# A change to a kernel

A Trainium2 kernel in raw Bass. Each change is traced through the code before it is run; then its result is given, and at the end why.

## The inputs

From the reference program:

~~~python
kernel_name = 'mk_seq_preln_d2_jaxref_r8_099da6'
~~~

The reference program's inputs, by name, type and shape:

~~~text
L0_attn_u: float32 [1, 2048, 128]
L0_attn_W_in: float32 [1064, 128]
L0_attn_conv_w: float32 [288, 1, 4]
L0_attn_conv_b: float32 [288]
L0_attn_dt_bias: float32 [8]
L0_attn_A_log: float32 [8]
L0_attn_D_param: float32 [8]
L0_attn_ln_gamma: float32 [256]
L0_attn_ln_beta: float32 [256]
L0_attn_W_gate: float32 [256, 256]
L0_attn_b_gate: float32 [256]
L0_attn_W_out: float32 [128, 512]
L0_ffn_ln1_w: float32 [128]
L0_ffn_ln1_b: float32 [128]
L0_ffn_ln2_w: float32 [128]
L0_ffn_ln2_b: float32 [128]
L0_ffn_Wqkv: float32 [128, 384]
L0_ffn_bqkv: float32 [384]
L0_ffn_Wo: float32 [128, 128]
L0_ffn_bo: float32 [128]
L0_ffn_gate_W: float32 [128, 8]
L0_ffn_fc1_w: float32 [8, 512, 128]
L0_ffn_fc1_b: float32 [8, 512]
L0_ffn_fc2_w: float32 [8, 128, 512]
L0_ffn_fc2_b: float32 [8, 128]
L1_attn_in_proj_w: float32 [128, 512]
L1_attn_in_proj_b: float32 [512]
L1_attn_conv_w: float32 [256, 1, 4]
L1_attn_conv_b: float32 [256]
L1_attn_x_proj_w: float32 [256, 288]
L1_attn_x_proj_b: float32 [288]
L1_attn_dt_proj_w: float32 [16, 256]
L1_attn_dt_proj_b: float32 [256]
L1_attn_D: float32 [256]
L1_attn_out_proj_w: float32 [256, 128]
L1_attn_out_proj_b: float32 [128]
L1_ffn_w1_w: float32 [512, 128]
L1_ffn_w1_s: float32 [512]
L1_ffn_w2_w: float32 [512, 128]
L1_ffn_w2_s: float32 [512]
L1_ffn_h1_w: float32 [512, 512]
L1_ffn_h1_s: float32 [512]
L1_ffn_h2_w: float32 [512, 512]
L1_ffn_h2_s: float32 [512]
L1_ffn_w3_w: float32 [128, 512]
L1_ffn_w3_s: float32 [128]
~~~

## The kernel

This version passes the check below. Parts that the changes do not touch are left out, as marked.

~~~python
from contextlib import ExitStack
import concourse.bass as bass
from concourse import mybir
F32 = mybir.dt.float32
F32R = mybir.dt.float32r
BF16 = mybir.dt.bfloat16
ALU = mybir.AluOpType
ACT = mybir.ActivationFunctionType
AX = mybir.AxisListType
P = 128
T = 2048
D = 128
BLK = 512
NB = T // BLK
TPB = BLK // P
# ... lines 16 to 22 left out
FC = FF // P
# ... lines 24 to 32 left out
XA, XB, BREP, CREP, DTREP, Z0A, Z0B, X0A, X0B = range(9)
PJ_ORDER = (BREP, CREP, DTREP, Z0A, Z0B, X0A, X0B, XA, XB)
PJ_ACT = (BREP, CREP, DTREP, Z0A, Z0B)
_COLS = [
    ("conv0_w", 4 * CONV), ("conv0_b", 4), ("dt_bias", 1), ("a_log", 1), ("d0", 2), ("gamma", 2), ("beta", 2),
    ("b_gate", 2), ("ln1_w", 1), ("ln1_b", 1), ("ln2_w", 1), ("ln2_b", 1), ("bq", 1), ("bk", 1),
# ... lines 39 to 42 left out
COL = {}
_n = 0
for _name, _w in _COLS:
    COL[_name] = _n
    _n += _w
NCOL = _n
class Order:
    def __init__(self, eng, sem):
        self.eng, self.sem, self.n = eng, sem, 0
    def did(self, ins):
        ins.then_inc(self.sem, 1)
        self.n += 1
        return self.n
    def wait(self, n=None):
        self.eng.wait_ge(self.sem, self.n if n is None else n)
# ... lines 58 to 61 left out
    def bank(self, *name):
        return self.banks[self.at[name] % len(self.banks)]
# ... lines 64 to 68 left out
def build(nc, a):
# ... lines 70 to 76 left out
    def sb(name, shape, dt, at=None):
        size = 4 if dt in (F32, F32R) else 2
        for s in shape[1:]:
            size *= s
        size = (size + 31) // 32 * 32
        if at is None:
            at = free[0]
            free[0] += size
        t = nc.alloc_sbuf_tensor_at(name, shape, dt, offset=at + BASE)
        t_end[name] = at + size
        return t
    t_end = {}
    BASE = (nc.sbuf_base + 31) // 32 * 32
    with ctx:
        x_tok = sb("x_tok", [P, NT, D], F32)
        cols = sb("cols", [P, NCOL], F32)
        ident = sb("ident", [P, P], F32)
        identb = sb("identb", [P, P], BF16)
        maskneg = sb("maskneg", [P, P], BF16)
        headmask = sb("headmask", [P, H0, HD0], F32)
# ... lines 97 to 102 stand in the diff
        ln_rs = sb("ln_rs", [P, 2, TPB], F32)
        xn = sb("xn", [P, TPB, D], F32)
        xT = [sb("xT_hi", [D, BLK], F32R), sb("xT_lo", [D, BLK], F32R)]
        SHARED = free[0]
        inner = sb("inner", [P, NT, D], F32)
        I_END = free[0]
        VW = HA * (HDA + 1)
        KZ_BYTES, QA_BYTES, V_BYTES = HA * BLK * 2, HA // 2 * BLK * 2, (NT * VW + 32) * 4
        KZ = [[I_END + (NB * half + b) * KZ_BYTES // 2 for b in range(NB)] for half in range(2)]
        QA = [I_END + NB * KZ_BYTES + b * QA_BYTES for b in range(NB)]
        V_AT = QA[0] + NB * QA_BYTES
        P_AT = V_AT + V_BYTES
        free[0] = KZ[0][0]
        cacc = sb("cacc", [P, 2, BLK], F32)
        wk = sb("wk", [P, CONV, DI], F32)
        assert free[0] <= KZ[0][1]
        free[0] = KZ[0][1]
# ... lines 120 to 124 left out
        assert free[0] <= KZ[1][0]
        free[0] = KZ[1][0]
        convin = sb("convin", [P, 2, CONV - 1 + BLK], F32)
        free[0] = max(free[0], KZ[1][1])
        dt, cs, ecs, bdec = ([sb(f"{n}_even", [P, BLK], F32)] for n in ("dt", "cs", "ecs", "bdec"))
        free[0] = max(free[0], KZ[1][2])
        cs_bc = sb("cs_bc", [P, CS_SLOTS, H0, P], F32)
        xdt = sb("xdt", [P, 2, H0, HD0], F32)
        stmp = sb("stmp", [P, DI], F32)
        dt_tok = sb("dt_tok", [P, 2, H0], F32)
        ncs_tok = sb("ncs_tok", [P, 2, H0], F32)
        yst = sb("yst", [P, TPB, 6], F32)
        ymv = sb("ymv", [P, TPB, 2], F32)
        assert free[0] <= QA[0]
        free[0] = QA[0]
        w_raw = sb("w_raw", [P, 9 * P], F32)
        x0T = sb("x0T", [D, CONV - 1 + BLK], F32)
# ... lines 142 to 155 stand in the diff
        yn = sb("yn", [P, TPB, DI], F32)
        yg = sb("yg", [P, 2, BLK], F32)
        sg = sb("sg", [P, 2, BLK], F32)
        y2 = sb("y2", [P, 2, BLK], F32)
        tap_bc = sb("tap_bc", [P, CONV, DI], F32, at=t_end["y2"] - 4096)
        P_END = P_AT + 2 * 4 * 2 * BLK * 4
        assert free[0] <= P_END
        free[0] = P_END
        qk_parts = sb("qk_parts", [P, 2, 3, BLK], BF16)
        blank = sb("blank", [P, 2, BLK], BF16)
        free[0] = max(free[0], A_NEED)
        A_END = free[0]
        wqkv_raw = sb("wqkv_raw", [P, 3, P], F32)
        nx = sb("nx", [P, BLK], F32)
        pl_st = sb("pl_st", [P, TPB, 6], F32)
        pl_mv = sb("pl_mv", [P, TPB, 2], F32)
        pl_ve = sb("pl_ve", [P, 2, TPB], F32)
        pl_rs = sb("pl_rs", [P, 2, TPB], F32)
# ... lines 174 to 273 left out
        bank = [psum[:, i, :] for i in range(8)]
        s_pair = [psum[:, 0:2, :], psum[:, 2:4, :]]
        S = {n: sem(n) for n in """
            ln_var ln_rstd ln_turned ln_xn pj_act pj_dve xT_lo yn_done yg_done sg_done end_act x_mixed xT_hi
            pj_filled dec_done tok_dve turned m_done xs_ready e_done e_causal y_done state_done
            s_filled yt_filled yb_filled gate_filled out_filled conv_hist dt_done
            dt_lnd cs_done eb_done conv_done y2_done y_var y_rstd cs_saved nx_ready parts_rest
# ... lines 281 to 289 left out
            in_win in_taps wk_ready in_wg in_wo stored pool_order consts act_order a_ready dve_order consts_r
            """.split()}
        def C(name, j=0, w=1):
            return cols[:, COL[name] + j:COL[name] + j + w]
        def ln_stats_dve(o, dve, u, src, double=False, wait=True):
            for i in range(TPB):
                o.did(dve.bn_stats(ln_st[:, i, :], src[:, i, :]))
            o.wait()
            for i in range(TPB):
                o.did(dve.bn_aggr(ln_mv[:, i, :], ln_st[:, i, :]))
            o.wait()
            if double:
                o.did(dve.tensor_scalar(ln_ve[:, 1, :], ln_mv[:, :, 1], 1.0 + EPS, EPS * EPS, ALU.mult, ALU.add))
            dve.tensor_scalar(ln_ve[:, 0, :], ln_mv[:, :, 1], EPS, None, ALU.add).then_inc(S["ln_var"], 1)
            if wait:
                dve.wait_ge(S["ln_rstd"], u + 1)
        def ln_apply_dve(dve, u, src, dst, which):
            if u >= 1:
                dve.wait_ge(S["ln_turned"], u)
            for i in range(TPB):
                ins = dve.tensor_scalar(dst[:, i, :], src[:, i, :], ln_mv[:, i, 0:1], ln_rs[:, which, i:i + 1],
                                        ALU.subtract, ALU.mult)
# ... lines 312 to 337 left out
        def mixer_fills(what, b, n):
            return {("front", 0): [("x", b, 0)], ("front", 1): [("pj", b, j) for j in PJ_ORDER[0:2]],
                    ("front", 2): [("pj", b, j) for j in PJ_ORDER[2:7]], ("front", 3): [("pj", b, j) for j in PJ_ORDER[7:9]],
                    ("end", 0): [("yt", b, 0), ("yt", b, 1)], ("end", 1): [("yb", b, 0), ("yb", b, 1)],
                    ("end", 3): [("gate", b, 0), ("gate", b, 1)], ("end", 4): [("out", b, 0)],
                    ("end", 5): [("mix", b, 0)], ("prep", 1): [("px", b, 0)],
                    ("prep", 2): [("pq", b, 0), ("pk", b, 0), ("pv", b, 0)]}.get((what, n), [])
        def mixer_emptied(kind, b, j):
            if kind == "pj":
                return (S["pj_act"], 5 * b + PJ_ACT.index(j) + 1) if j in PJ_ACT else (S["xs_ready"], 4 * b + j + 3) if j <= XB \
                    else (S["pj_dve"], 2 * b + j - 6)
            return {"x": (S["xT_hi"], b + 1), "yt": (S["yn_done"], 2 * b + j + 1), "yb": (S["yg_done"], 2 * b + j + 1),
                    "gate": (S["sg_done"], 2 * b + j + 1), "out": (S["end_act"], b + 1),
                    "mix": (S["x_mixed"], b + 1), "px": (S["nx_ready"], b + 1), "pq": (S["qk_evac"], 2 * b + 1),
                    "pk": (S["qk_evac"], 2 * b + 2), "pv": (S["v_done"], b + 1)}[kind]
        ring = Fillings(bank[0:3] + bank[5:7], [name for n in range(5) for name in mixer_fills("front", 0, n)] +
                        [name for g in range(G_END) for part in mixer_parts(g) for name in mixer_fills(*part)], mixer_emptied)
        def front_pe(pe, b, part):
            if part == 0:
                ln_pe(pe, b, ring.take(pe, "x", b, 0))
            if part in (1, 2):
# ... lines 359 to 361 left out
                for j in PJ_ORDER[0:2] if part == 1 else PJ_ORDER[2:7]:
                    out = ring.take(pe, "pj", b, j)
                    pe.matmul(out[:, :], w_raw[:, j * P:(j + 1) * P], x0T[:, CONV - 1:], start=True, stop=True).then_inc(S["pj_filled"], 1)
            if part == 3:
                if b == 0:
                    pe.wait_ge(S["wk_ready"], CONV)
                for j in PJ_ORDER[7:9]:
                    out = ring.take(pe, "pj", b, j)
# ... lines 370 to 374 left out
        def chunk_front_pe(pe, g):
# ... lines 376 to 382 left out
            pe.transpose(turn_a[:, 2 * P:3 * P], bdec[b % 2][:, cc], ident[:, :]).then_inc(S["turned"], 1)
# ... lines 384 to 388 left out
            pe.matmul(turn_b[:, 2 * P:3 * P], xs[b % 2][0:NS0, 2, cc], xs[b % 2][0:NS0, 3, cc], start=True, stop=True).then_inc(S["turned"], 1)
# ... lines 390 to 406 left out
        def end_pe(pe, b, part):
            if part == 0:
                pe.wait_ge(S["y_done"], TPB * (b + 1))
                for pair in range(2):
                    out = ring.take(pe, "yt", b, pair)
# ... lines 412 to 416 left out
            elif part == 1:
                pe.wait_ge(S["yn_done"], 2 * b + 2)
                for half in range(2):
                    out = ring.take(pe, "yb", b, half)
# ... lines 421 to 423 left out
            elif part == 3:
                pe.wait_ge(S["yg_done"], 2 * b + 2)
                if b == 0:
                    pe.wait_ge(S["in_wg"], 16)
                for m in range(2):
                    out = ring.take(pe, "gate", b, m)
                    for k in range(2):
                        ins = pe.matmul(out[:, :], wg_raw[:, 2 * k + m, :], yg[:, k, :], start=(k == 0), stop=(k == 1))
                    ins.then_inc(S["gate_filled"], 1)
            elif part == 4:
                pe.wait_ge(S["pj_dve"], 2 * b + 2)
                pe.wait_ge(S["y2_done"], b + 1)
                out = ring.take(pe, "out", b, 0)
                for k in range(4):
                    src = skip[:, b % 3, k, :] if k < 2 else y2[:, k - 2, :]
                    ins = pe.matmul(out[:, :], wg_raw[:, 4 + k, :], src, start=(k == 0), stop=(k == 3))
                ins.then_inc(S["out_filled"], 1)
            elif part == 5:
                out = ring.take(pe, "mix", b, 0)
                pe.wait_ge(S["end_act"], b + 1)
                for i in range(TPB):
                    ins = pe.transpose(out[:, i * P:(i + 1) * P], dte[:, i * P:(i + 1) * P], ident[:, :])
                ins.then_inc(S["out_filled"], 1)
        def front_act(o, act, b, part):
            def pj(j):
                act.wait_ge(S["pj_filled"], 9 * b + PJ_ORDER.index(j) + 1)
                return ring.bank("pj", b, j)[:, :]
            if part == 0:
                act.wait_ge(S["ln_turned"], b + 1)
                if b == 0:
                    act.wait_ge(S["consts"], 1)
                    act.activation(x0T[:, 0:CONV - 1], one[:, 0:1].broadcast_to([P, CONV - 1]), ACT.Copy, scale=0.0)
                else:
                    act.wait_ge(S["pj_filled"], 9 * b)
                    act.wait_ge(S["xT_hi"], b)
                    o.did(act.activation(x0T[:, 0:CONV - 1], x0T[:, BLK:], ACT.Copy))
                    o.wait()
                act.activation(x0T[:, CONV - 1:], ring.bank("x", b, 0)[:, :], ACT.Copy).then_inc(S["xT_hi"], 1)
            elif part == 1:
                act.wait_ge(S["conv_hist"], b + 1)
# ... lines 464 to 484 stand in the diff
                act.wait_ge(S["cs_done"], b + 1)
                if b >= 1:
                    act.wait_ge(S["dec_done"], b)
                act.activation(ecs[b % 2][:, :], cs[b % 2][:, :], ACT.Exp)
                for c in range(TPB):
                    cc = slice(c * P, (c + 1) * P)
                    ins = act.activation(eb[:, cc], cs[b % 2][:, cc], ACT.Exp, scale=-1.0, bias=cs[b % 2][:, (c + 1) * P - 1:(c + 1) * P])
                ins.then_inc(S["eb_done"], 1)
                for n, j in enumerate((BREP, CREP)):
                    act.wait_ge(S["conv_done"], 2 * b + n + 1)
                    act.activation(xs[b % 2][:, j, :], cacc[:, n, :], ACT.Silu, bias=C("conv0_b", j)).then_inc(S["xs_ready"], 1)
                for j in (XA, XB):
                    act.activation(xs[b % 2][:, j, :], pj(j), ACT.Silu, bias=C("conv0_b", j)).then_inc(S["xs_ready"], 1)
        cs_rows = nc.dram_tensor("cs_rows", (NB, H0, BLK), F32, kind="Internal").ap()
        cs_in = [sem(f"cs_in{n}") for n in range(CS_SLOTS)]
        def cs_save_sp(sp, b):
# ... lines 501 to 514 left out
        def chunk_act(act, g):
# ... lines 516 to 519 left out
                act.wait_ge(S["m_done"], 2 * (g - 1))
            for h in range(H0):
                ins = act.activation(edec[:, s, h, :], cs_bc[:, g % CS_SLOTS, h, :], ACT.Exp, bias=ncs_tok[:, s, h:h + 1])
                if h % 4 == 3:
                    ins.then_inc(S["e_done"], 1)
        def chunk_pool(pool, g):
            for half in range(2):
                pool.wait_ge(S["e_done"], 2 * g + half + 1)
                tile = edec[:, g % 2, 4 * half:4 * half + 4, :]
                pool.affine_select(out=tile, in_=tile, compare_op=ALU.is_ge, fill=0.0, base=0,
                                   pattern=[[0, 4], [1, P]], channel_multiplier=-1).then_inc(S["e_causal"], 1)
        def end_act(act, b, part):
            if part == 1:
                if b >= 1:
                    act.wait_ge(S["y2_done"], b)
                for half in range(2):
                    act.wait_ge(S["yb_filled"], 2 * b + half + 1)
# ... lines 537 to 548 stand in the diff
            return dve.tensor_tensor(out, value, hi.bitcast(F32), ALU.subtract)
        conv0_at = {}
        def conv0_dve(o, dve, b, taps):
            for k in taps:
                for j in range(2):
                    w = C("conv0_w", CONV * (BREP + j) + k)
                    if k == 0:
                        dve.wait_ge(S["pj_act"], 5 * b + j + 1)
                        conv0_at[j] = o.did(dve.tensor_scalar(cacc[:, j, :], convin[:, j, 0:BLK], w, None, ALU.mult))
                        continue
                    o.wait(conv0_at[j])
                    ins = dve.scalar_tensor_tensor(cacc[:, j, :], convin[:, j, k:k + BLK], w, cacc[:, j, :], ALU.mult, ALU.add)
                    if k < CONV - 1:
                        conv0_at[j] = o.did(ins)
                    else:
                        ins.then_inc(S["conv_done"], 1)
        def front_early_dve(o, dve, b, part):
            if part == 0:
                src = x_tok[:, b * TPB:(b + 1) * TPB, :]
                ln_stats_dve(o, dve, b, src)
                ln_apply_dve(dve, b, src, xn, 0)
            elif part == 2:
                dve.wait_ge(S["conv_hist"], b + 1)
                if b >= 1:
# ... lines 573 to 581 stand in the diff
                    dve.wait_ge(S["cs_saved"], 16 * (b - 1))
                for c in range(TPB):
                    cc = slice(c * P, (c + 1) * P)
                    ins = dve.tensor_tensor_scan(cs[b % 2][:, cc], one[:, 0:1].broadcast_to([P, P]), dtA[:, cc], 0.0,
                                                 ALU.mult, ALU.add)
                ins.then_inc(S["cs_done"], 1)
                conv0_dve(o, dve, b, (2, 3))
        def front_late_dve(o, dve, b, part):
            if part == 0:
                if b == 0:
                    dve.memset(convin[:, :, 0:CONV - 1], 0.0).then_inc(S["conv_hist"], 1)
                else:
                    dve.tensor_copy(convin[:, :, 0:CONV - 1], convin[:, :, BLK:BLK + CONV - 1]).then_inc(S["conv_hist"], 1)
            elif part == 2:
                if b >= 3:
                    dve.wait_ge(S["out_filled"], 2 * (b - 3) + 1)
                for n in range(2):
                    dve.wait_ge(S["pj_filled"], 9 * b + PJ_ORDER.index(X0A) + n + 1)
                    dve.wait_ge(S["pj_act"], 5 * b + 4 + n)
                    dve.tensor_tensor(skip[:, b % 3, n, :], ring.bank("pj", b, X0A + n)[:, :], sz[:, n, :], ALU.mult).then_inc(S["pj_dve"], 1)
        def front_pool(o, pool, b, part):
            if part == 0:
                ln_pool(pool, b)
            elif part == 3:
                if b >= 2:
                    pool.wait_ge(S["state_done"], TPB * (b - 1) + 1)
                pool.wait_ge(S["xs_ready"], 4 * b + 2)
                pool.wait_ge(S["eb_done"], b + 1)
                o.did(pool.tensor_tensor(bdec[b % 2][:, :], xs[b % 2][:, 2, :], eb[:, :], ALU.mult))
                pool.tensor_tensor(cdec[b % 2][:, :], xs[b % 2][:, 3, :], ecs[b % 2][:, :], ALU.mult).then_inc(S["dec_done"], 1)
        def end_pool(o, pool, b, part):
# ... lines 613 to 623 stand in the diff
            if g >= 2:
                dve.wait_ge(S["s_filled"], g - 1)
            dve.tensor_copy(dt_tok[:, s, :], turn_a[:, 0:P:NS0]).then_inc(S["tok_dve"], 1)
            dve.tensor_scalar(ncs_tok[:, s, :], turn_a[:, P:2 * P:NS0], -1.0, None, ALU.mult).then_inc(S["tok_dve"], 1)
            dve.tensor_copy(bd_tok[:, s, :], turn_a[:, 2 * P:3 * P]).then_inc(S["tok_dve"], 1)
            dve.wait_ge(S["turned"], 2 * g + 2)
            dve.wait_ge(S["tok_dve"], 4 * g + 1)
            dve.tensor_tensor(xdt[:, s, :, :], turn_b[:, 0:2 * P].rearrange("p (h d) -> p h d", h=H0),
                              dt_tok[:, s, :].unsqueeze(2).broadcast_to([P, H0, HD0]), ALU.mult).then_inc(S["tok_dve"], 1)
        def chunk_mid_dve(dve, g):
            s = g % 2
            for half in range(2):
                hs = slice(4 * half, 4 * half + 4)
                dve.wait_ge(S["e_causal"], 2 * g + half + 1)
                dve.tensor_tensor(mdec[:, s, hs, :], edec[:, s, hs, :],
                                  turn_b[:, 2 * P:3 * P].unsqueeze(1).broadcast_to([P, 4, P]), ALU.mult).then_inc(S["m_done"], 1)
        def chunk_back_dve(o, dve, g):
# ... lines 641 to 645 left out
            for half in range(2):
                ins = dve.scalar_tensor_tensor(y_fm[b % 2][:, half, cc], xs[b % 2][:, half, cc], C("d0", half),
                                               ys_bank[:, half * P:(half + 1) * P], ALU.mult, ALU.add)
            dve.tensor_tensor(stmp[:, :], ys_bank[:, 2 * P:4 * P], headmask[:, :, :].rearrange("p h d -> p (h d)"),
                              ALU.mult).then_inc(S["y_done"], 1)
            dve.wait_ge(S["y_done"], g + 1)
            dve.scalar_tensor_tensor(state[:, (g + 1) % 2, :], state[:, g % 2, :], ecs[b % 2][:, (c + 1) * P - 1:(c + 1) * P],
                                     stmp[:, :], ALU.mult, ALU.add).then_inc(S["state_done"], 1)
        def end_early_dve(o, dve, b, part):
            if part != 1:
                return
            for i in range(TPB):
                dve.wait_ge(S["yt_filled"], 2 * b + i // 2 + 1)
                src = ring.bank("yt", b, i // 2)[:, (i % 2) * DI:(i % 2 + 1) * DI]
                o.did(dve.bn_stats(yst[:, i, :], src))
            o.wait()
            for i in range(TPB):
                o.did(dve.bn_aggr(ymv[:, i, :], yst[:, i, :]))
            o.wait()
            dve.tensor_scalar(ln_ve[:, 0, :], ymv[:, :, 1], EPS, None, ALU.add).then_inc(S["y_var"], 1)
            dve.wait_ge(S["y_rstd"], b + 1)
            if b >= 1:
                dve.wait_ge(S["yb_filled"], 2 * b)
            for i in range(TPB):
                src = ring.bank("yt", b, i // 2)[:, (i % 2) * DI:(i % 2 + 1) * DI]
                ins = dve.tensor_scalar(yn[:, i, :], src, ymv[:, i, 0:1], ln_rs[:, 0, i:i + 1], ALU.subtract, ALU.mult)
# ... lines 672 to 677 stand in the diff
                dve.tensor_tensor(xb, ring.bank("mix", b, 0)[:, :].rearrange("p (i d) -> p i d", i=TPB), xb,
                                  ALU.add).then_inc(S["x_mixed"], 1)
        SCALE = HDA ** -0.5
        part_dram = nc.dram_tensor("qk_part_rows", (2, 3, P, T), BF16, kind="Internal").ap()
        Q_ROWS, K_ROWS = (0, 0, 1, 1, 0, 2), (0, 1, 0, 1, 2, 0)
        M_ROW = len(Q_ROWS) * HDA
        m_loaded = [sem(f"m_loaded{n}") for n in range(4)]
        ITEMS = [(b, grp) for b in range(NB) for grp in range(4)]
        def units(k):
            b, grp = ITEMS[k]
            return [(b, 4 * grp + hh, i, c) for hh in range(4) for i in range(TPB) for c in range(b + 1)]
        unit_base = [0]
        for k in range(16):
            unit_base.append(unit_base[-1] + len(units(k)))
        def unit_share(k, step):
            steps = 2 * (ITEMS[k][0] + 1)
# ... lines 694 to 698 left out
        def prep_bank(kind, b):
            return fill_bank(kind, b) if b == NB - 1 else ring.bank(kind, b, 0)
        def prep_take(pe, kind, b):
            return take(pe, kind, b) if b == NB - 1 else ring.take(pe, kind, b, 0)
# ... lines 703 to 717 left out
        def prep_act(act, b, n):
            if n == 1:
# ... lines 720 to 722 left out
                act.activation(nx[:, :], prep_bank("px", b)[:, :], ACT.Identity, scale=C("ln1_w"), bias=C("ln1_b")).then_inc(S["nx_ready"], 1)
            elif n == 2:
                for j, (kind, bias) in enumerate((("pq", "bq"), ("pk", "bk"))):
# ... lines 726 to 729 left out
                    act.activation(qk_parts[:, j, 0, :], prep_bank(kind, b)[:, :], ACT.Identity, bias=C(bias))
                    act.activation(qk_f[:, j, :], prep_bank(kind, b)[:, :], ACT.Identity, bias=C(bias)).then_inc(S["qk_evac"], 1)
            elif n == 3:
                for j in range(2):
                    act.wait_ge(S["parts_rest"], 2 * b + j + 1)
                    act.activation(qk_parts[:, j, 1, :], qk_r[:, j, :], ACT.Copy).then_inc(S["parts_mid"], 1)
        def prep_pool(o, pool, b, n):
# ... lines 737 to 740 left out
            elif n == 1:
# ... lines 742 to 745 left out
                pool.tensor_tensor(ib, ib, bo[:, :].unsqueeze(1).broadcast_to([P, TPB, D]), ALU.add).then_inc(S["bo_added"], 1)
# ... lines 747 to 756 left out
        def prep_dve(o, dve, b, n):
            u = NB + b
            src = x_tok[:, b * TPB:(b + 1) * TPB, :]
            if n == 0:
# ... lines 761 to 763 left out
                o.wait()
                for i in range(TPB):
                    o.did(dve.bn_aggr(pl_mv[:, i, :], pl_st[:, i, :]))
                o.wait()
                o.did(dve.tensor_scalar(pl_ve[:, 1, :], pl_mv[:, :, 1], 1.0 + EPS, EPS * EPS, ALU.mult, ALU.add))
                dve.tensor_scalar(pl_ve[:, 0, :], pl_mv[:, :, 1], EPS, None, ALU.add).then_inc(S["ln_var"], 1)
            elif n == 1:
                dve.wait_ge(S["ln_rstd"], u + 1)
                dve.wait_ge(S["ln_turned"], u)
                for i in range(TPB):
                    ins = dve.tensor_scalar(xn[:, i, :], src[:, i, :], pl_mv[:, i, 0:1], pl_rs[:, 1, i:i + 1],
                                            ALU.subtract, ALU.mult)
                ins.then_inc(S["ln_xn"], 1)
                for i in range(TPB):
                    ins = dve.tensor_scalar(inner[:, b * TPB + i, :], src[:, i, :], pl_mv[:, i, 0:1], pl_rs[:, 0, i:i + 1],
                                            ALU.subtract, ALU.mult)
                ins.then_inc(S["inner_ready"], 1)
            elif n == 2:
# ... lines 782 to 786 left out
                dve.tensor_tensor(v_out, prep_bank("pv", b)[:, :].rearrange("p (i h e) -> p i h e", i=TPB, e=HDA),
                                  bv[:, :].rearrange("p (h e) -> p h e", e=HDA).unsqueeze(1).broadcast_to([P, TPB, HA, HDA]),
                                  ALU.add).then_inc(S["v_done"], 1)
# ... lines 790 to 821 left out
        def prep_sp(sp):
# ... lines 823 to 827 left out
            sp.wait_ge(S["pj_act"], 5 * NB)
# ... lines 829 to 837 left out
            sp.wait_ge(S["dt_done"], NB)
# ... lines 839 to 967 left out
        def mneg_dve(o, dve, k):
# ... lines 969 to 974 left out
            dve.tensor_scalar(mneg[:, k % 2, :], mneg[:, k % 2, :], -1.0, None, ALU.mult).then_inc(S["mneg_done"], 1)
# ... lines 976 to 1019 left out
        def probs_act(act, k, kp, hh):
# ... lines 1021 to 1027 left out
            act.activation(probs[:, st % 2, hh, :, lo:], s_pair[n % 2][:, :, lo:], ACT.Exp, scale=SCALE).then_inc(S["p_done"], 1)
# ... lines 1029 to 1093 left out
        def o_copy_act(act, k):
# ... lines 1095 to 1097 left out
            act.activation(o_sb[:, :], bank[7][:, :], ACT.Copy).then_inc(S["o_copied"], 1)
# ... lines 1099 to 1117 left out
        def tail_tok_dve(dve, k):
# ... lines 1119 to 1128 left out
            dve.tensor_tensor(dst, tok[:, :, :, 0:HDA], rden[:, k % 2, :, :, :].broadcast_to([P, TPB, 4, HDA]),
                              ALU.mult).then_inc(S["on_done"], 1)
# ... lines 1131 to 1133 left out
        def tail_att_dve(dve, b):
# ... lines 1135 to 1137 left out
            dve.tensor_tensor(ib, tail_bank("att", b)[:, :].rearrange("p (i d) -> p i d", i=TPB), ib,
                              ALU.add).then_inc(S["att_done"], 1)
# ... lines 1140 to 1208 left out
        def route_act(act, kind, b):
            if kind == "nx":
# ... lines 1211 to 1214 left out
                act.activation(nx2f[:, :], tail_bank("route_x", b)[:, :], ACT.Identity, scale=C("ln2_w"),
                               bias=C("ln2_b")).then_inc(S["nx2_ready"], 1)
            elif kind == "ex":
                act.wait_ge(S["lgm_done"], b + 1)
                act.activation(ex8[:, :, :], lg[:, :, :], ACT.Exp).then_inc(S["ex8_done"], 1)
            else:
                act.wait_ge(S["gT_filled"], b + 1)
                act.activation(gT[:, b * BLK:(b + 1) * BLK], tail_bank("route_gT", b)[0:NE, :], ACT.Copy).then_inc(S["gT_done"], 1)
        def route_stats_dve(o, dve, b):
            dve.wait_ge(S["att_done"], b + 1)
            ln_stats_dve(o, dve, 2 * NB + b, inner[:, b * TPB:(b + 1) * TPB, :], wait=False)
# ... lines 1226 to 1237 left out
        def route_top2_dve(o, dve, b):
# ... lines 1239 to 1249 left out
            o.wait(n_max - 1)
            o.did(dve.tensor_tensor(equal[:, :, :, :], equal[:, :, :, :], lower8[:, :, :].unsqueeze(1).broadcast_to(shape), ALU.mult))
            o.wait(n_max)
            dve.tensor_tensor(lg[:, :, :], lg[:, :, :], lgm[:, :, :].broadcast_to([P, TPB, NE]), ALU.subtract).then_inc(S["lgm_done"], 1)
            o.wait()
            o.did(dve.tensor_tensor(above[:, :, :, :], above[:, :, :, :], equal[:, :, :, :], ALU.add))
            o.wait()
            o.did(dve.tensor_reduce(rank[:, :, :], above[:, :, :, :], AX.X, ALU.add))
            o.wait()
        def route_gates_dve(o, dve, b):
            dve.wait_ge(S["ex8_done"], b + 1)
            o.did(dve.scalar_tensor_tensor(rank[:, :, :], rank[:, :, :], 1.5, ex8[:, :, :], ALU.is_lt, ALU.mult))
            o.wait()
            o.did(dve.tensor_reduce(lgm[:, :, 0], rank[:, :, :], AX.X, ALU.add))
            o.wait()
            o.did(dve.reciprocal(lgm[:, :, 0], lgm[:, :, 0]))
            o.wait()
            if b >= 1:
                dve.wait_ge(S["gT_filled"], b)
            dve.tensor_tensor(gates[:, :, :], rank[:, :, :], lgm[:, :, :].broadcast_to([P, TPB, NE]),
                              ALU.mult).then_inc(S["gates_done"], 1)
# ... lines 1271 to 1292 left out
        def experts_act(act, n):
# ... lines 1294 to 1296 left out
            for m in range(FC):
                act.wait_ge(S["hid_filled"], FC * n + m + 1)
                act.activation(hid[:, n % HID_SLOTS, m, :], moe_fill.bank("hid", n, m)[:, :], ACT.Gelu,
                               bias=C("fc1_b", FC * e + m)).then_inc(S["gelu_done"], 1)
        def experts_dve(dve, n):
            dve.wait_ge(gate_in[n % G_SLOTS], 16 * (n // G_SLOTS + 1))
            for half in range(2):
                dve.wait_ge(S["gelu_done"], FC * n + FC // 2 * (half + 1))
                part = hid[:, n % HID_SLOTS, FC // 2 * half:FC // 2 * (half + 1), :]
                dve.tensor_tensor(part, part, gate_bc[n % G_SLOTS][:, :].unsqueeze(1).broadcast_to([P, FC // 2, BLK]),
                                  ALU.mult).then_inc(S["hid_gated"], 1)
        def split_weights_act(act, e):
            act.wait_ge(slot_in[e % EW_SLOTS], 16 * (e // EW_SLOTS + 1))
            act.activation(ew_hi[e % EW_SLOTS][:, :, :], ew_raw[e % EW_SLOTS][:, 0:FC, :], ACT.Copy).then_inc(S["ew_split_hi"], 1)
# ... lines 1311 to 1355 left out
        def experts_copy_act(act, b):
# ... lines 1357 to 1359 left out
            act.activation(moe_sb[:, b % 2, :], bank[b][:, :], ACT.Copy).then_inc(S["moe_copied"], 1)
        def experts_add_dve(dve, b):
            dve.wait_ge(S["moe_turned"], b + 1)
            xb = x_tok[:, b * TPB:(b + 1) * TPB, :]
            dve.tensor_tensor(xb, moe_fill.bank("turn", b, 0)[:, :].rearrange("p (i d) -> p i d", i=TPB), xb,
                              ALU.add).then_inc(S["moe_added"], 1)
# ... lines 1366 to 1430 left out
        def inner_pool(pool, b):
            xb, ib = (t[:, b * TPB:(b + 1) * TPB, :] for t in (x_tok, inner))
            pool.wait_ge(S["att_done"], b + 1)
            pool.tensor_tensor(xb, xb, ib, ALU.add)
        def moe_pool(o, pool):
            pool.wait_ge(S["s_scores"], 4 * step_base[14])
            o.did(pool.memset(lower8[:, :, :], 1.0))
            o.wait()
# ... lines 1439 to 1527 left out
        def scan_front_act(o, act, b, part):
            if part == "apply":
# ... lines 1530 to 1532 left out
                for i in range(TPB):
                    ins = act.activation(xn[:, i, :], x_tok[:, b * TPB + i, :], ACT.Identity, scale=ln_rs[:, 0, i:i + 1],
                                         bias=ln_nb[:, i:i + 1])
                ins.then_inc(S["ln_xn"], 1)
            elif part == "hi":
# ... lines 1538 to 1540 left out
                act.activation(x1T[:, :], scan_bank("x", b, 0)[:, :], ACT.Copy).then_inc(S["xT_hi"], 1)
            elif part == "x":
                if b >= 1:
                    act.wait_ge(S["conv_done"], 2 * NB + 2 * b)
                    act.activation(cin1[:, :, 0:CONV - 1], cin1[:, :, BLK:BLK + CONV - 1], ACT.Copy).then_inc(S["conv_hist"], 1)
                act.wait_ge(S["conv_hist"], NB + b + 1)
                for j in range(2):
                    act.wait_ge(S["c_in_filled"], 4 * b + j + 1)
                    act.activation(cin1[:, j, CONV - 1:], scan_bank("in", b, j)[:, :], ACT.Identity,
                                   bias=C("in1_b", j)).then_inc(S["c_in_read"], 1)
            elif part == "tap":
                for j in range(2):
# ... lines 1553 to 1556 left out
                    act.activation(scan_bank("cv", b, j)[:, :], cin1[:, j, 0:BLK], ACT.Identity,
                                   scale=C("conv1_w", CONV * j)).then_inc(S["c_tap"], 1)
            elif part == "z":
                if b >= 2:
                    act.wait_ge(S["y1_ready"], b - 1)
                for j in range(2):
                    act.wait_ge(S["c_in_filled"], 4 * b + j + 3)
                    act.activation(sz1[b % 2][:, j, :], scan_bank("in", b, 2 + j)[:, :], ACT.Silu,
                                   bias=C("in1_b", 2 + j)).then_inc(S["c_in_read"], 1)
            elif part == "xc":
                for j in range(2):
# ... lines 1568 to 1570 left out
                    act.activation(xc[:, j, :], scan_bank("cv", b, j)[:, :], ACT.Silu, bias=C("conv1_b", j)).then_inc(S["xc_ready"], 1)
            elif part == "u":
                if b >= 2:
                    act.wait_ge(S["c_out_filled"], b - 1)
                for m in range(2):
                    act.wait_ge(S["c_u_filled"], 2 * b + m + 1)
                    act.activation(u1[:, b % 2, m, :], scan_bank("u", b, m)[:, :], ACT.Identity,
                                   bias=C("xu_b", m)).then_inc(S["c_u_read"], 1)
            elif part == "db":
# ... lines 1580 to 1583 left out
                act.activation(dB[:, :], scan_bank("db", b, 0)[:, :], ACT.Identity,
                               bias=C("xdB_b")).then_inc(S["c_db_read"], 1)
            elif part == "dt":
                for m in range(2):
                    act.wait_ge(S["c_dt_filled"], 2 * b + m + 1)
                    act.activation(dv1[:, m, :], scan_bank("dt", b, m)[:, :], ACT.Identity,
                                   bias=C("dt1_b", m)).then_inc(S["c_dt_read"], 1)
            elif part == "abs":
                act.wait_ge(S["c_dt_read"], 2 * b + 2)
                o.did(act.activation(da1[:, :, :], dv1[:, :, :], ACT.Abs))
                o.wait()
                abs_done[b] = o.did(act.activation(da1[:, :, :], da1[:, :, :], ACT.Exp, scale=-1.0))
            else:
                act.wait_ge(S["act_order"], abs_done[b])
                act.activation(da1[:, :, :], da1[:, :, :], ACT.Ln, bias=one[:, 0:1]).then_inc(S["dt_lnd"], 1)
        conv1_at = {}
        abs_done = {}
        def scan_front_dve(o, dve, b, part):
            if part == "stats":
# ... lines 1603 to 1605 left out
                o.wait()
                for i in range(TPB):
                    o.did(dve.bn_aggr(ln_mv[:, i, :], ln_st[:, i, :]))
                o.wait()
                if b == 0:
                    dve.memset(cin1[:, :, 0:CONV - 1], 0.0).then_inc(S["conv_hist"], 1)
                o.did(dve.tensor_scalar(ln_ve[:, 1, :], ln_mv[:, :, 0], -1.0, None, ALU.mult))
                o.wait()
                dve.tensor_scalar(ln_ve[:, 0, :], ln_mv[:, :, 1], EPS, None, ALU.add).then_inc(S["ln_var"], 1)
            elif part in ("conv0", "conv1"):
                for k in (1, 2) if part == "conv0" else (3,):
                    for j in range(2):
                        acc = scan_bank("cv", b, j)[:, :]
                        if k == 1:
                            dve.wait_ge(S["c_tap"], 2 * b + j + 1)
                        else:
                            o.wait(conv1_at[j])
                        ins = dve.scalar_tensor_tensor(acc, cin1[:, j, k:k + BLK], C("conv1_w", CONV * j + k), acc, ALU.mult, ALU.add)
                        if k < CONV - 1:
                            conv1_at[j] = o.did(ins)
# ... lines 1626 to 1632 stand in the diff
                o.did(dve.scalar_tensor_tensor(delta[:, b % 2, :, :], dv1[:, :, :], 0.0, da1[:, :, :], ALU.max, ALU.add))
            else:
                o.wait()
                for m in range(2):
                    dve.wait_ge(S["c_u_read"], 2 * b + m + 1)
                    dve.scalar_tensor_tensor(du[:, b % 2, m, :], scan_bank("u", b, m)[:, :], C("xu_b", m), delta[:, b % 2, m, :],
                                             ALU.add, ALU.mult).then_inc(S["delta_ready"], 1)
        def state_sum_pe(pe, b, n):
            pe.wait_ge(S["scanned"], NS1 * b + n + 1)
            if n == 0 and b >= 1:
                pe.wait_ge(S["y1_ready"], b)
            for j in range(2):
                ins = pe.matmul(bank[j][:, :], ident[:, :], hst[:, (NS1 * b + n) % HBUF, j, :], start=(n == 0), stop=(n == NS1 - 1))
            ins.then_inc(S["summed"], 1)
        def state_act(act, b, n):
            k = NS1 * b + n
            if n == 0:
# ... lines 1650 to 1652 left out
            act.activation(decay[k % 2], delta[:, b % 2, :, :], ACT.Exp, scale=-float(n + 1)).then_inc(S["decay_done"], 1)
# ... lines 1654 to 1677 left out
        def state_pool(pool, b, n):
# ... lines 1679 to 1687 left out
            pool.tensor_tensor(drive[:, k % DRIVE_SLOTS, :, :], du[:, b % 2, :, :], rows.unsqueeze(1).broadcast_to([P, 2, BLK]),
                               ALU.mult).then_inc(S["drive_done"], 1)
        def scan_front_pool(o, pool, b, part):
            pool.wait_ge(S["ln_var"], LN_C + b + 1)
            o.did(pool.tensor_tensor(ln_rs[:, 0, :], ln_ve[:, 0, :], mhalf[:, 0:TPB], ALU.pow))
            o.wait()
            pool.tensor_tensor(ln_nb[:, :], ln_ve[:, 1, :], ln_rs[:, 0, :], ALU.mult).then_inc(S["ln_rstd"], 1)
        def state_dve(o, dve, b, n):
# ... lines 1696 to 1701 left out
            for j in range(2):
                init = 0.0 if b == 0 else hlast[:, n, j:j + 1]
                ins = dve.tensor_tensor_scan(hst[:, k % HBUF, j, :], decay[k % 2][:, j, :], drive[:, k % DRIVE_SLOTS, j, :], init,
                                             ALU.mult, ALU.add)
            ins.then_inc(S["scanned"], 1)
        def state_last_act(act, b, n):
            k = NS1 * b + n
            act.wait_ge(S["scanned"], k + 1)
            act.activation(hlast[:, n, :], hst[:, k % HBUF, :, BLK - 1], ACT.Copy).then_inc(S["hlast_done"], 1)
        def scan_y_dve(o, dve, b):
            dve.wait_ge(S["summed"], NS1 * (b + 1))
            u = u1[:, b % 2, :, :]
            for j in range(2):
                n = o.did(dve.scalar_tensor_tensor(bank[j][:, :], u[:, j, :], C("d1", j), bank[j][:, :], ALU.mult, ALU.add))
            for j in range(2):
                o.wait(n - 1 + j)
                ins = dve.tensor_tensor(u[:, j, :], bank[j][:, :], sz1[b % 2][:, j, :], ALU.mult)
# ... lines 1719 to 1728 left out
        def scan_post_dve(dve, b):
            dve.wait_ge(S["c_out_filled"], b + 1)
            xb = x_tok[:, b * TPB:(b + 1) * TPB, :]
            dve.tensor_tensor(xb, scan_bank("out", b, 0)[:, :].rearrange("p (i d) -> p i d", i=TPB), xb,
                              ALU.add).then_inc(S["c_mixed"], 1)
# ... lines 1734 to 1777 left out
        def scan_bias_pool(pool, b):
            pool.wait_ge(S["c_mixed"], b + 1)
            xb = x_tok[:, b * TPB:(b + 1) * TPB, :]
            pool.tensor_tensor(xb, xb, out1_b[:, :].unsqueeze(1).broadcast_to([P, TPB, D]), ALU.add).then_inc(S["x1_done"], 1)
# ... lines 1782 to 1847 left out
        def net_hi_act(act, b):
            act.wait_ge(S["ln_turned"], LN_D + b + 1)
            act.activation(xT[0][:, :], net_fill.bank("x", b, 0)[:, :], ACT.Copy).then_inc(S["xT_hi"], 1)
        def net_act(act):
            act.wait_ge(S["c_mixed"], NB)
            net_hi_act(act, 0)
            for b in range(NB):
                for m in range(HC):
# ... lines 1856 to 1858 left out
                    act.activation(fa[:, m % 2, :], net_fill.bank("w1", b, m)[:, :], ACT.Silu,
                                   scale=C("w1_s", m)).then_inc(S["f_a_done"], 1)
                for m in range(HC):
                    act.wait_ge(S["f_prod"], HC * b + m + 1)
                    act.activation(fhs[0][:, 0, m, :], fh[:, m, :], ACT.Copy).then_inc(S["f_hi"], 1)
                for l, scale in enumerate(("h1_s", "h2_s")):
                    for m in range(HC):
# ... lines 1866 to 1868 left out
                        act.activation(fh[:, m, :], src, ACT.Gelu, scale=C(scale, m))
                        act.activation(fhs[0][:, l + 1, m, :], src, ACT.Gelu, scale=C(scale, m)).then_inc(S["f_g_hi"], 1)
# ... lines 1871 to 1875 left out
                act.activation(fo[:, b % 2, :], net_fill.bank("w3", b, 0)[:, :], ACT.Identity, scale=C("w3_s")).then_inc(S["f_o_done"], 1)
# ... lines 1877 to 1884 left out
        def net_add_dve(dve, b):
            src = x_tok[:, b * TPB:(b + 1) * TPB, :]
            dve.wait_ge(S["f_turned"], b + 1)
            dve.tensor_tensor(src, net_fill.bank("turn", b, 0)[:, :].rearrange("p (i d) -> p i d", i=TPB), src,
                              ALU.add).then_inc(S["f_added"], 1)
        def net_dve(o, dve):
            net_lo_dve(dve, 0)
            for b in range(NB):
                for m in range(HC):
# ... lines 1894 to 1897 left out
                    dve.scalar_tensor_tensor(fh[:, m, :], net_fill.bank("w2", b, m)[:, :], C("w2_s", m), fa[:, m % 2, :],
                                             ALU.mult, ALU.mult).then_inc(S["f_prod"], 1)
# ... lines 1900 to 1920 left out
        def fweights_act(act, c):
            act.wait_ge(fw_in[c % 2], 16 * (c // 2 + 1))
            act.activation(fw[0][:, 4 * c:4 * c + 4, :], fw_raw[:, c % 2, :, :], ACT.Copy).then_inc(S["fw_hi"], 1)
# ... lines 1924 to 1928 left out
        def _(sp):
            sp.dma_start(x_tok[:, :, :], a["x"].rearrange("b (i p) d -> p (b i) d", p=P)).then_inc(S["in_x"], 16)
            sp.dma_start(cols[:, :], a["cols"]).then_inc(S["in_x"], 16)
            sp.dma_start(w_raw[:, :], a["win"]).then_inc(S["in_win"], 16)
            sp.dma_start(tap_bc[:, :, :].rearrange("p k m -> p (k m)"), a["taps"].partition_broadcast(P)).then_inc(S["in_taps"], 16)
            sp.dma_start(wg_raw[:, :, :], a["wgo"].rearrange("p (j m) -> p j m", m=P)).then_inc(S["in_wg"], 16)
# ... lines 1935 to 1949 left out
        def _(pool):
# ... lines 1951 to 1955 left out
            o.did(pool.memset(one[:, :], 1.0))
            o.wait()
# ... lines 1958 to 1963 left out
            o.wait()
# ... lines 1965 to 1969 left out
            for k in range(CONV):
                pool.tensor_tensor(wk[:, k, :], w_raw[:, 0:DI], tap_bc[:, k, :], ALU.mult).then_inc(S["wk_ready"], 1)
            pool.memset(v9[:, :], 1.0).then_inc(S["v_ones"], 1)
            o.did(pool.memset(blank[:, :, :], 1.0))
            o.wait()
# ... lines 1975 to 1977 left out
            o.wait()
# ... lines 1979 to 1981 left out
            for n in range(1, 5):
                front_pool(o, pool, 0, n)
            for g in range(G_END):
                if g < G:
                    chunk_pool(pool, g)
                for what, b, n in sorted(mixer_parts(g), key=lambda part: part[2] != 0):
                    if what == "front":
                        front_pool(o, pool, b, n)
                    elif what == "prep":
                        prep_pool(o, pool, b, n)
                    else:
                        end_pool(o, pool, b, n)
            for n in range(4):
                prep_pool(o, pool, NB - 1, n)
            moe_pool(o, pool)
        @block.scalar
# ... lines 1998 to 2003 stand in the diff
            for g in range(G_END):
                if g < G:
                    chunk_act(act, g)
                for what, b, n in mixer_parts(g):
                    if what == "front":
                        front_act(o, act, b, n)
                    elif what == "prep":
                        prep_act(act, b, n)
                    else:
                        end_act(act, b, n)
            act.wait_ge(S["x_mixed"], NB)
            attention_act(act)
            moe_act(o, act)
            scan_act(o, act)
            net_act(act)
        @block.vector
        def _(dve):
# ... lines 2021 to 2025 left out
            dve.tensor_scalar(a_neg[:, :], a_neg[:, :], -1.0, None, ALU.mult).then_inc(S["consts_r"], 1)
# ... lines 2027 to 2083 left out
def host_layout(x):
# ... lines 2085 to 2121 left out
    put = {
        "conv0_w": np.concatenate(conv, 1), "conv0_b": np.stack(convb, 1),
        "dt_bias": np.repeat(x["L0_attn_dt_bias"], NS0)[:, None], "a_log": np.repeat(x["L0_attn_A_log"], NS0)[:, None],
        "d0": vec(np.repeat(x["L0_attn_D_param"], HD0), 2), "gamma": vec(x["L0_attn_ln_gamma"], 2),
        "beta": vec(x["L0_attn_ln_beta"], 2), "b_gate": vec(x["L0_attn_b_gate"], 2),
# ... lines 2127 to 2137 left out
    out["cols"] = np.concatenate([put[n] for n, _ in _COLS], 1)
# ... lines 2139 to 2151 left out
~~~

## The check

Each version is built for the chip and then run in the instruction-level simulator with its race detector on. The run must end, and the outputs must be finite and agree with the reference within bounds. A version can fail by a data race, a semaphore race, a deadlock, NaN or inf, wrong values, a read of memory that it has not written, or a refusal by the build. The simulator fills memory that was never written with NaN and refuses most reads of bytes that still belong to an earlier tile.

## Change 1, to the kernel above

~~~diff
--- before.py
+++ after.py
@@ -97,6 +97,7 @@
         mhalf = sb("mhalf", [P, 8], F32)
         one = sb("one", [P, 1], F32)
         a_neg = sb("a_neg", [P, 1], F32)
+        half_gate = sb("half_gate", [P, 2], F32)
         ln_st = sb("ln_st", [P, TPB, 6], F32)
         ln_mv = sb("ln_mv", [P, TPB, 2], F32)
         ln_ve = sb("ln_ve", [P, 2, TPB], F32)
@@ -142,14 +143,12 @@
         dtA = sb("dtA", [P, BLK], F32)
         y_fm_even = sb("y_fm_even", [P, 2, BLK], F32)
         cdec = [sb("cdec_even", [P, BLK], F32)]
-        dtv = sb("dtv", [P, BLK], F32)
         skip = sb("skip", [P, 3, 2, BLK], F32)
         state = sb("state", [P, 2, DI], F32)
         bd_tok = sb("bd_tok", [P, 2, P], F32)
         assert free[0] <= V_AT, (free[0], V_AT)
         free[0] = P_AT
         wg_raw = sb("wg_raw", [P, 8, P], F32)
-        dta = sb("dta", [P, BLK], F32)
         dte = sb("dte", [P, BLK], F32)
         eb = sb("eb", [P, BLK], F32)
         sz = sb("sz", [P, 2, BLK], F32)
@@ -464,21 +463,16 @@
                 for j in (BREP, CREP):
                     act.activation(convin[:, j - BREP, CONV - 1:], pj(j), ACT.Copy).then_inc(S["pj_act"], 1)
             elif part == 2:
-                if b >= 1:
-                    act.wait_ge(S["dt_done"], b)
-                act.activation(dtv[:, :], pj(DTREP), ACT.Identity, bias=C("dt_bias")).then_inc(S["pj_act"], 1)
+                if b >= 2:
+                    act.wait_ge(S["dt_done"], b - 1)
+                    act.wait_ge(S["turned"], 2 * TPB * (b - 1))
+                o.did(act.activation(dt[b % 2][:, :], pj(DTREP), ACT.Exp, bias=C("dt_bias")))
+                o.wait()
+                act.activation(dt[b % 2][:, :], dt[b % 2][:, :], ACT.Ln, bias=one[:, 0:1]).then_inc(S["pj_act"], 1)
                 if b >= 1:
                     act.wait_ge(S["pj_dve"], 2 * b)
                 for n, j in enumerate((Z0A, Z0B)):
                     act.activation(sz[:, n, :], pj(j), ACT.Silu).then_inc(S["pj_act"], 1)
-                act.wait_ge(S["pj_act"], 5 * b + 3)
-                o.did(act.activation(dta[:, :], dtv[:, :], ACT.Abs))
-                o.wait()
-                if b >= 3:
-                    act.wait_ge(S["out_filled"], 2 * (b - 3) + 2)
-                o.did(act.activation(dte[:, :], dta[:, :], ACT.Exp, scale=-1.0))
-                o.wait()
-                act.activation(dta[:, :], dte[:, :], ACT.Ln, bias=one[:, 0:1]).then_inc(S["dt_lnd"], 1)
             elif part == 3:
                 if b >= 2:
                     act.wait_ge(S["state_done"], TPB * (b - 1) + 1)
@@ -537,12 +531,16 @@
                     act.activation(yg[:, half, :], ring.bank("yb", b, half)[:, :], ACT.Identity,
                                    scale=C("gamma", half), bias=C("beta", half)).then_inc(S["yg_done"], 1)
             elif part == 3:
+                if b == 0:
+                    act.wait_ge(S["in_wg"], 16)
+                    act.activation(wg_raw[:, 6:8, :], wg_raw[:, 6:8, :], ACT.Copy, scale=0.5)
                 for m in range(2):
                     act.wait_ge(S["gate_filled"], 2 * b + m + 1)
-                    act.activation(sg[:, m, :], ring.bank("gate", b, m)[:, :], ACT.Sigmoid,
-                                   bias=C("b_gate", m)).then_inc(S["sg_done"], 1)
+                    act.activation(sg[:, m, :], ring.bank("gate", b, m)[:, :], ACT.Tanh, scale=0.5,
+                                   bias=half_gate[:, m:m + 1]).then_inc(S["sg_done"], 1)
             elif part == 4:
-                act.wait_ge(S["dt_lnd"], min(b + 3, NB))
+                if b >= 1:
+                    act.wait_ge(S["out_filled"], 2 * b)
                 act.wait_ge(S["out_filled"], 2 * b + 1)
                 act.activation(dte[:, :], ring.bank("out", b, 0)[:, :], ACT.Copy).then_inc(S["end_act"], 1)
         def lo_part(dve, out, value, hi):
@@ -573,9 +571,7 @@
                     dve.wait_ge(S["xs_ready"], 4 * b)
                 conv0_dve(o, dve, b, (0, 1))
             elif part == 3:
-                dve.wait_ge(S["dt_lnd"], b + 1)
-                o.did(dve.scalar_tensor_tensor(dt[b % 2][:, :], dtv[:, :], 0.0, dta[:, :], ALU.max, ALU.add))
-                o.wait()
+                dve.wait_ge(S["pj_act"], 5 * b + 3)
                 dve.tensor_scalar(dtA[:, :], dt[b % 2][:, :], a_neg[:, 0:1], None, ALU.mult).then_inc(S["dt_done"], 1)
                 dve.wait_ge(S["dt_done"], b + 1)
                 if b >= 2:
@@ -613,11 +609,6 @@
             if part == 1:
                 pool.wait_ge(S["y_var"], b + 1)
                 pool.tensor_tensor(ln_rs[:, 0, :], ln_ve[:, 0, :], mhalf[:, 0:TPB], ALU.pow).then_inc(S["y_rstd"], 1)
-            elif part == 3:
-                pool.wait_ge(S["sg_done"], 2 * b + 2)
-                if b >= 1:
-                    pool.wait_ge(S["out_filled"], 2 * (b - 1) + 1)
-                pool.tensor_tensor(y2[:, :, :], sg[:, :, :], yg[:, :, :], ALU.mult).then_inc(S["y2_done"], 1)
         def chunk_front_dve(dve, g):
             s = g % 2
             dve.wait_ge(S["turned"], 2 * g + 1)
@@ -672,6 +663,13 @@
                 if i % 2:
                     ins.then_inc(S["yn_done"], 1)
         def end_late_dve(o, dve, b, part):
+            if part == 3:
+                if b >= 1:
+                    dve.wait_ge(S["out_filled"], 2 * (b - 1) + 1)
+                for m in range(2):
+                    dve.wait_ge(S["sg_done"], 2 * b + m + 1)
+                    ins = dve.scalar_tensor_tensor(y2[:, m, :], sg[:, m, :], 1.0, yg[:, m, :], ALU.add, ALU.mult)
+                ins.then_inc(S["y2_done"], 1)
             if part == 5:
                 dve.wait_ge(S["out_filled"], 2 * b + 2)
                 xb = x_tok[:, b * TPB:(b + 1) * TPB, :]
@@ -1626,7 +1624,7 @@
                         else:
                             ins.then_inc(S["conv_done"], 1)
             elif part == "delta":
-                dve.wait_ge(S["dt_lnd"], NB + b + 1)
+                dve.wait_ge(S["dt_lnd"], b + 1)
                 if b >= 2:
                     dve.wait_ge(S["decay_done"], NS1 * (b - 1))
                     dve.wait_ge(S["drive_done"], NS1 * (b - 1))
@@ -1998,6 +1996,7 @@
         def _(act):
             o = Order(act, S["act_order"])
             act.wait_ge(S["in_x"], 32)
+            act.activation(half_gate[:, :], cols[:, COL["b_gate"]:COL["b_gate"] + 2], ACT.Copy, scale=0.5)
             act.activation(a_neg[:, :], C("a_log"), ACT.Exp).then_inc(S["a_ready"], 1)
             for n in range(5):
                 front_act(o, act, 0, n)
~~~

### Trace

1. The diff, hunk by hunk.
 - A new SBUF tile `half_gate` [P,2] is added, 32 bytes padded.
 - `dtv` is removed below `V_AT` and `dta` is removed above `P_AT`. Each was 2048 bytes, so later tiles move down.
 - `front_act` part 2 computes Exp then Ln straight into `dt[b % 2]`. The third `pj_act` increment moves to the Ln, and the Abs/Exp/Ln chain with its `dt_lnd` increment goes.
 - `end_act` part 3 halves `wg_raw[:, 6:8, :]` once and uses Tanh. Part 4 waits on `out_filled` instead of `dt_lnd`.
 - `front_early_dve` part 3 waits on `pj_act` and no longer writes `dt`.
 - The y2 product moves from `end_pool` to `end_late_dve` part 3.
 - The scan's `delta` waits on `dt_lnd` at b + 1.
 - ACT writes `half_gate` at its start.

2. `half_gate`: who writes it before the Tanh reads it? ACT does, after `act.wait_ge(S["in_x"], 32)`, which covers both loads of 16, `cols` among them. The read is much later on ACT. Between them `front_act` part 2 has `o.did(...)` and `o.wait()`. The Trainium skill says the ScalarE queue is strict FIFO, so that wait also covers the older write. This closes.

3. The arithmetic. Sigmoid(z) = (tanh(z/2) + 1)/2. Tanh gets scale 0.5 and bias `half_gate` = b/2. DVE forms (sg + 1.0) * yg, twice the old y2. The out matmul uses `wg_raw[:, 4 + k, :]`, with y2 for k = 2, 3, hence slots 6 and 7, and those are halved. Old softplus max(v,0) + ln(1+exp(-|v|)) equals ln(1+exp(v)) for moderate v. Values agree.

4. Does PE read slots 6 and 7 before they are halved? Part 4 on PE waits `y2_done` >= 1. DVE increments that after `sg_done` 1 and 2, and ACT issues those behind the halving. The gate matmuls read slots 2k+m = 0..3 only. The in-place Copy waits `in_wg` 16, the full DMA count. Ordered.

5. `dt` as an ACT output. For b = 0 and 1 no wait is needed among the mixer's own uses. For b = 2, `dt_done` >= 1 says DVE has read block 0's dt, and `turned` >= 8 says four chunks at two increments each are through. For b = 3 the values are 2 and 16, block 1's. DVE reads after `pj_act` >= 5b+3, which is the Ln. The 5b+1 and 5b+2 increments come earlier on ACT and the Z increments are 5b+4 and 5b+5, so the numbering holds. The DTREP bank is released by that same count, after Exp has read it. Ln reads `one` after `consts` was waited on, and `o.wait()` orders Exp before Ln.

6. `dt_lnd`: the mixer no longer increments it, and the scan's last branch gives one per block. `delta` at b + 1 takes values 1..4, which match. Printed waits on the old count are all gone.

7. `dte`: ACT at block b overwrites what PE transposed for block b-1. `out_filled` counts out b as 2b+1 and mix b as 2b+2, so `out_filled` >= 2b means mix b-1 is complete. For b = 1 this is 2. Closed.

8. y2 on DVE. The overwrite waits `out_filled` 2(b-1)+1, as Pool did. ACT refills yg after `y2_done` b, still one increment per block. `tap_bc` ends where y2 ends and both are 4096 bytes, so they coincide. Pool's reads of it end at `wk_ready` CONV, which PE awaits in front part 3 before any gate fill, so DVE's y2 write lies behind them. Could DVE stall the ring? It waits on `sg_done` in its late slot, where part 5 already waits for same-step PE work. The DVE loop itself is left out, but no printed line makes a cycle.

9. Addresses above `P_AT`: wg_raw 4096, dte 2048, eb 2048, sz 4096, yn 4096, then yg, sg and y2 at 4096 each, total 28672, below `P_END` at 32768. The probs written there come after ACT's `x_mixed` wait of NB. This part is safe.

10. Addresses from `QA[0]`, which later hold attention operands. Groups of four heads in four groups give HA = 16, so `QA_BYTES` = 8192, with borders at 8192, 16384 and 24576. Before: w_raw 0–4608, x0T to 6688, dtA to 8736, y_fm_even to 12832, cdec to 14880, dtv to 16928, skip to 29216. After: skip starts at 14880 and ends at 27168, state ends at 29216, bd_tok at 30240.

11. Does that move change who must be finished before `QA[1]` (8192–16384) is filled? Before, it held dtA, y_fm_even, cdec_even and 1504 bytes of dtv. Their last uses are dt and cs work of block 3 and block 2's readers. Now its last 1504 bytes are skip slot 0. Since `skip[:, b % 3, ...]` gives 3 % 3 = 0, block 3 uses that slot. DVE writes it in front part 2, and PE reads it in the out matmul of block 3, which brings `out_filled` to 7.

12. The attention loads are in `prep_sp`, whose printed waits are `pj_act` 5*NB and `dt_done` NB, in that order with work between. Both are reached in block 3's front, before its chunks and its out matmul. `dt_done` NB fits the old tenants dtA and dtv exactly, and the diff does not alter these waits. A load into `QA[1]` gated by them would write skip slot 0 while PE's read of block 3 is pending. The load lines and any further wait are left out, so this cannot be settled completely.

13. Weighing. The new synchronisation in steps 2 to 8 holds. The risky point is the silent shift of skip into `QA[1]`, with unchanged release waits that suited dtv. No printed wait in `prep_sp` covers block 3's out matmul. The forecast is an unordered DMA write against skip, reported as a data race, with a pass remaining possible if a left-out wait covers it.

Verdict before the run: it fails with a data race (chance of passing: 44 in 100).

### Result

The version failed with a data race.

~~~text
RaceCondition: Single-core race (core 0)
READ(skip_89) without proper synchronization with prior op WRITE(qa_122) that updates parts_loaded_odd to 64, but this READ only waited on parts_loaded_odd >= 0. The prior op is SDMA packets on HWDGE queue of SP (qSPDynamicHW) engines 0,1,2,3,4,5,6,7,8,9,10,11,12,13,14,15 (#78 on engine 0).
Prior Instruction I-319 :  SP DMACopy out=[dt.bfloat16@qa_122_set+790528:[[16384, 16], [512, 8], [1, 512]]] in=[dt.bfloat16@blank_102_set+49664:[[1024, 16], [0, 8], [1, 512]]] queue=qSPDynamicHW mode=Copy oob_is_err=True cce_op=AluOpType.bypass single_packet=False ant_dge_precooked=False  update:S[parts_loaded_odd]+=16
Current Instruction I-7650 :  PE Matmult wait:S[yg_done]>=7 out=[dt.float32@psum_set+3072:[[4096, 128], [1, 512]]] in=[dt.float32@skip_89_set:[[3072, 128], [1, 512]], dt.float32@wg_raw_92_set+512:[[1024, 128], [1, 128]]] start_tensor_calc=True stop_tensor_calc=False tile_size=(128, 128) tile_position=(0, 0) 
~~~

## Trying a fix

Steps 11 and 12 found it: `skip_89` is slot 0 of `skip`, read by block 3's out matmul; `qa_122` is likely `QA[1]`, loaded under `parts_loaded_odd`. Removing `dtv` moved `skip` below `QA[2]`. A repair must keep `skip` out of `QA[1]`; a later load would change the schedule.

~~~diff
--- before.py
+++ after.py
@@ -144,4 +144,5 @@
         y_fm_even = sb("y_fm_even", [P, 2, BLK], F32)
         cdec = [sb("cdec_even", [P, BLK], F32)]
+        free[0] = max(free[0], QA[2])
         skip = sb("skip", [P, 3, 2, BLK], F32)
         state = sb("state", [P, 2, DI], F32)
~~~

`skip` now starts at 16384, the start of `QA[2]`, and ends at 28672; `state` ends at 30720 and `bd_tok` at 31744, below `V_AT` at 32768. Slot 0 again lies only in `QA[2]` and slot 2 only in `QA[3]`, as before the change, so the old release waits fit again. The remaining risk is a later fault that the stopped run hid, such as a left-out `dt_lnd` wait in the scan. A pass is likely. Chance of passing: 85 in 100.

The patched version passed the check.

The run confirms that keeping `skip` off `QA[1]` removes the race, and the check found no second fault; the patched version was not run on a chip. The patch cures the fault by address alone: no wait is added, and change 1 stays whole. It leaves the 1504 bytes from 14880 to 16384 without a mixer tile. Two names in the try need correction. `skip_89` is the whole tile, and the matmul reads the start of its slot 0. `qa_122` is not one block: its row in the message is 16384 bf16 elements, 32768 bytes, which is four blocks, and the copy covers bytes 8192 to 16384 of each row it writes, the range of `QA[1]`. That `qa_122` starts at `QA[0]` rests on left-out allocation lines. The waits that release `QA[2]` and `QA[3]` are left out too, so the pass alone speaks for their fit. The pass alone speaks for any left-out `dt_lnd` waits.

## Why change 1 failed

The rule that decides the case is that a DMA which writes bytes for a later tenant must be ordered, here by waits, after the earlier tenant's last access to them. The Trainium skill calls unsynchronised concurrent access to the same memory a real hazard. In the passing kernel `dtv` filled 14880–16928, so `skip` lay beyond `QA[1]` and the early load of that block did not touch it. A chip could feed `blank` bytes to the matmul (not run).

The trace in hindsight. The forecast was right, and steps 10 to 12 decided it. One remark is false: step 12 says that `dt_done` NB fits dtA and dtv exactly. The increment comes with the write of dtA, and the `tensor_tensor_scan` reads dtA only after that count, so it covers dtv's last read but not dtA's. The forecast does not rest on this. Step 12 left open whether a hidden wait covered the load; the message settles that for the PE read against the copy from `blank`, which the trace had not singled out. The DVE write named in step 11 is not in the message. Step 8's remark on the DVE loop rested on left-out lines; the patched version keeps that y2 code and passes, so no deadlock occurred there.

To carry over. When a tile is added, resized or deleted in a bump-allocated region that later tiles overlay, recompute the offsets of every tile behind it, and check that each byte's new tenant is finished at the waits which release that range.
